# Shorter start and end of a hand-synchronised gated graph network kernel: split first load, reordered set-up, and last group finished by feature half

A Trainium2 kernel in raw Bass, reviewed for correctness before it was run.

## The reference

~~~python
import numpy as np
import jax
import jax.numpy as jnp
def _softmax(x, axis=-1):
    return jax.nn.softmax(x, axis=axis)
def _gelu(x):
    return jax.nn.gelu(x, approximate=True)
def _silu(x):
    return jax.nn.silu(x)
def _sigmoid(x):
    return jax.nn.sigmoid(x)
def _layernorm(x, axis=-1, eps=1e-05):
    m = jnp.mean(x, axis=axis, keepdims=True)
    v = jnp.var(x, axis=axis, keepdims=True)
    return (x - m) / jnp.sqrt(v + eps)
def _scatter_add(tgt, idx, src, axis=0):
    return tgt.at[idx].add(src)
def _segment_sum(src, seg, n):
    return jax.ops.segment_sum(src, seg, n)
kernel_name = 'mk_adj_preln_d1_adj_r2_3c8eb3'
def setup_inputs(seed: int=0):
    np.random.seed(seed)
    _w = jnp.asarray
    def _rec_inputs():
        import jax
        import jax.numpy as jnp
        _gk = jax.random.key(seed)
        x = 7.22e-05 + 1 * jax.random.normal(jax.random.fold_in(_gk, 1), (32, 256, 256), jnp.float32)
        _a = jax.random.bernoulli(jax.random.fold_in(_gk, 2), 0.015625, (256, 256))
        _a = jnp.logical_or(_a, jnp.swapaxes(_a, -1, -2))
        _a = jnp.logical_or(_a, jnp.eye(256, dtype=bool))
        _af = _a.astype(jnp.float32)
        _af = _af * jax.random.uniform(jax.random.fold_in(_gk, 3), (256, 256), jnp.float32, 0.05, 0.00390622)
        adj = _af
        return (x, adj)
    x, adj = _rec_inputs()
    def _L0_gnn_setup():
        import jax, jax.numpy as jnp
        import numpy as np
        B, N, D, T = (64, 128, 256, 3)
        def _lin(v, W, b):
            return jnp.einsum('...i,oi->...o', v, W) + b
        key = jax.random.key(seed)
        ks = jax.random.split(key, 12)
        s2 = 1.0 / np.sqrt(2 * D)
        s1 = 1.0 / np.sqrt(D)
        return {'x': jax.random.normal(ks[0], (B, N, D), jnp.float32), 'in_mat': jax.random.uniform(ks[1], (N, N), jnp.float32) / N, 'out_mat': jax.random.uniform(ks[2], (N, N), jnp.float32) / N, 'w3_w': jax.random.normal(ks[3], (D, 2 * D), jnp.float32) * s2, 'w3_b': jnp.zeros((D,), jnp.float32), 'u3_w': jax.random.normal(ks[4], (D, D), jnp.float32) * s1, 'u3_b': jnp.zeros((D,), jnp.float32), 'w4_w': jax.random.normal(ks[5], (D, 2 * D), jnp.float32) * s2, 'w4_b': jnp.zeros((D,), jnp.float32), 'w5_w': jax.random.normal(ks[6], (D, 2 * D), jnp.float32) * s2, 'w5_b': jnp.zeros((D,), jnp.float32), 'u5_w': jax.random.normal(ks[7], (D, D), jnp.float32) * s1, 'u5_b': jnp.zeros((D,), jnp.float32)}
    _L0_gnn_all = _L0_gnn_setup()
    _L0_gnn_in = {k: v for k, v in _L0_gnn_all.items() if k in ('w3_w', 'w3_b', 'u3_w', 'u3_b', 'w4_w', 'w4_b', 'w5_w', 'w5_b', 'u5_w', 'u5_b')}
    del _L0_gnn_all
    return {'x': x, 'adj': adj, 'L0_gnn_w3_w': _L0_gnn_in['w3_w'], 'L0_gnn_w3_b': _L0_gnn_in['w3_b'], 'L0_gnn_u3_w': _L0_gnn_in['u3_w'], 'L0_gnn_u3_b': _L0_gnn_in['u3_b'], 'L0_gnn_w4_w': _L0_gnn_in['w4_w'], 'L0_gnn_w4_b': _L0_gnn_in['w4_b'], 'L0_gnn_w5_w': _L0_gnn_in['w5_w'], 'L0_gnn_w5_b': _L0_gnn_in['w5_b'], 'L0_gnn_u5_w': _L0_gnn_in['u5_w'], 'L0_gnn_u5_b': _L0_gnn_in['u5_b']}
def reference(x, adj, L0_gnn_w3_w, L0_gnn_w3_b, L0_gnn_u3_w, L0_gnn_u3_b, L0_gnn_w4_w, L0_gnn_w4_b, L0_gnn_w5_w, L0_gnn_w5_b, L0_gnn_u5_w, L0_gnn_u5_b):
    import jax
    import jax.numpy as jnp
    def _L0_gnn_ref(x, in_mat, out_mat, w3_w, w3_b, u3_w, u3_b, w4_w, w4_b, w5_w, w5_b, u5_w, u5_b):
        import jax, jax.numpy as jnp
        import numpy as np
        B, N, D, T = (64, 128, 256, 3)
        def _lin(v, W, b):
            return jnp.einsum('...i,oi->...o', v, W) + b
        h = x
        for _ in range(T):
            a_in = jnp.einsum('nm,bmd->bnd', in_mat, h)
            a_out = jnp.einsum('nm,bmd->bnd', out_mat, h)
            av = jnp.concatenate([a_in, a_out], axis=-1)
            z = jax.nn.sigmoid(_lin(av, w3_w, w3_b) + _lin(h, u3_w, u3_b))
            r = jax.nn.sigmoid(_lin(av, w4_w, w4_b) + _lin(h, u3_w, u3_b))
            hv = jnp.tanh(_lin(av, w5_w, w5_b) + _lin(r * h, u5_w, u5_b))
            h = (1.0 - z) * h + z * hv
        return h
    h = jnp.maximum(_layernorm(x, axis=-1), 0.0)
    x = x + _L0_gnn_ref(h, adj, adj, L0_gnn_w3_w, L0_gnn_w3_b, L0_gnn_u3_w, L0_gnn_u3_b, L0_gnn_w4_w, L0_gnn_w4_b, L0_gnn_w5_w, L0_gnn_w5_b, L0_gnn_u5_w, L0_gnn_u5_b)
    return x
_drawn_inputs = setup_inputs
def setup_inputs(seed=0):
    import zlib
    import numpy as np
    out = dict(_drawn_inputs(seed))
    spreads = {'L0_gnn_w3_b': (0.0, 0.586),
     'L0_gnn_u3_b': (0.0, 0.511),
     'L0_gnn_w4_b': (0.0, 0.8),
     'L0_gnn_w5_b': (0.0, 0.1),
     'L0_gnn_u5_b': (0.0, 0.1)}
    factors = {'L0_gnn_w4_w': 6.146}
    for name, (base, spread) in spreads.items():
        noise = np.random.default_rng([zlib.crc32(name.encode()), seed]).standard_normal(out[name].shape)
        drawn = base * np.exp(spread * noise) if base else spread * noise
        out[name] = jnp.asarray(drawn.astype(out[name].dtype))
    for name, factor in factors.items():
        out[name] = (out[name] * factor).astype(out[name].dtype)
    return out
~~~

## The kernel before

This version passed the check below.

~~~python
from contextlib import ExitStack
import concourse.bass as bass
from concourse import mybir
F32 = mybir.dt.float32
F32R = mybir.dt.float32r
ALU = mybir.AluOpType
ACT = mybir.ActivationFunctionType
P = 128
EPS = 1e-5
ADJ, U3, W4, W5, W34, U5 = range(6)
def gnn_kernel(nc, x, adj, w3_w, w3_b, u3_w, u3_b, w4_w, w4_b, w5_w, w5_b, u5_w, u5_b, out):
    NBATCH, N, D = x.shape
    STEPS = 3
    GB = 512 // N
    ROWS = GB * N
    KC = D // P
    NCH = N // P
    RB = GB * NCH
    GROUPS = NBATCH // GB
    PAIRS = GROUPS // 2
    SEGS = 2 * STEPS
    LAST = PAIRS * SEGS - 1
    BK = 32
    BP = P // BK
    assert D == 256 and N == 256 and GROUPS % 2 == 0
    x_rows = x.rearrange("(g b) (p c) d -> g p b (c d)", b=GB, c=NCH)
    out_rows = out.rearrange("(g b) (p c) d -> g p b (c d)", b=GB, c=NCH)
    with ExitStack() as ctx:
        def sb(name, shape, dt=F32):
            return ctx.enter_context(nc.sbuf_tensor(name, shape, dt))
        def psum(name, shape):
            return ctx.enter_context(nc.psum_tensor(name, shape, F32))
        def sem(name):
            return ctx.enter_context(nc.semaphore(name))
        ident = sb("ident", [P, P])
        neg_half = sb("neg_half", [P, RB])
        warm = sb("warm", [P, 1])
        w_nat = {k: sb(f"{k}_nat", [P, KC, 2 * D]) for k in ("w3", "w4", "w5")}
        u_nat = {k: sb(f"{k}_nat", [P, KC, D]) for k in ("u3", "u5")}
        adj_nat = sb("adj_nat", [P, NCH, N])
        w_sum = {k: sb(f"{k}_sum", [P, KC, D]) for k in ("w3", "w4", "w5")}
        w_diff = sb("w_diff", [P, KC, D])
        mat_hi = sb("mat_hi", [P, 6, KC, D], F32R)
        mat_lo = sb("mat_lo", [P, 6, KC, D], F32R)
        bias_rows = sb("bias_rows", [5 * KC, P])
        bias_cols = sb("bias_cols", [P, 5 * KC])
        bias_z = sb("bias_z", [P, KC])
        bias_r = sb("bias_r", [P, KC])
        bias_h = sb("bias_h", [P, KC])
        x_in = [sb(f"x_in{q}", [P, RB, D]) for q in range(2)]
        x_keep = [sb(f"x_keep{q}", [P, RB, D]) for q in range(2)]
        normed = [sb(f"normed{q}", [P, RB, D]) for q in range(2)]
        nat_hi = [sb(f"nat_hi{q}", [P, RB, D], F32R) for q in range(2)]
        nat_lo = [sb(f"nat_lo{q}", [P, RB, D], F32R) for q in range(2)]
        hT = [sb(f"hT{q}", [P, KC, ROWS]) for q in range(2)]
        hT_hi = [sb(f"hT_hi{q}", [P, KC, ROWS], F32R) for q in range(2)]
        hT_lo = [sb(f"hT_lo{q}", [P, KC, ROWS], F32R) for q in range(2)]
        y_out = [sb(f"y_out{q}", [P, RB, D]) for q in range(2)]
        a_hi = sb("a_hi", [P, KC, ROWS], F32R)
        a_lo = sb("a_lo", [P, KC, ROWS], F32R)
        r = sb("r", [P, KC, ROWS])
        rh = sb("rh", [P, KC, ROWS])
        rh_hi = sb("rh_hi", [P, KC, ROWS], F32R)
        rh_lo = sb("rh_lo", [P, KC, ROWS], F32R)
        z = sb("z", [P, KC, ROWS])
        hv = sb("hv", [P, KC, ROWS])
        delta = sb("delta", [P, KC, ROWS])
        blocks = sb("blocks", [P, BP, KC, RB, BK])
        moved = sb("moved", [P, BP, KC, RB, BK])
        bounce = nc.dram_tensor("bounce", [P, BP, KC * RB * BK], F32, kind="Internal").ap()
        new_blocks = sb("new_blocks", [P, BP, KC, RB, BK])
        new_moved = sb("new_moved", [P, BP, KC, RB, BK])
        new_bounce = nc.dram_tensor("new_bounce", [P, BP, KC * RB * BK], F32, kind="Internal").ap()
        stats = sb("stats", [P, RB, 6])
        mean2 = sb("mean2", [P, RB])
        mdiff = sb("mdiff", [P, RB])
        msq = sb("msq", [P, RB])
        m2sum = sb("m2sum", [P, RB])
        var = sb("var", [P, RB])
        neg_mean = [sb(f"neg_mean{q}", [P, RB]) for q in range(2)]
        rstd = [sb(f"rstd{q}", [P, RB]) for q in range(2)]
        ps_a = psum("ps_a", [P, KC, ROWS])
        ps_r = psum("ps_r", [P, KC, ROWS])
        ps_h = psum("ps_h", [P, KC, ROWS])
        ps_t = psum("ps_t", [P, 2, ROWS])
        loaded = {k: sem(f"{k}_loaded") for k in ("adj", "u3", "w4", "w5", "w3", "u5")}
        b_loaded = sem("b_loaded")
        x_loaded = [sem("x_loaded_a"), sem("x_loaded_b")]
        y_free = [sem("y_free_a"), sem("y_free_b")]
        ident_zero = sem("ident_zero")
        ident_ready = sem("ident_ready")
        w_summed = sem("w_summed")
        mat_turned = sem("mat_turned")
        mat_hi_ready = sem("mat_hi_ready")
        mat_ready = sem("mat_ready")
        bias_turned = sem("bias_turned")
        bias_copied = sem("bias_copied")
        bias_ready = sem("bias_ready")
        tables_in = sem("tables_in")
        agg_done = sem("agg_done")
        r_pre_done = sem("r_pre_done")
        z_pre_done = sem("z_pre_done")
        hv_pre_done = sem("hv_pre_done")
        a_hi_ready = sem("a_hi_ready")
        a_split = sem("a_split")
        r_ready = sem("r_ready")
        z_ready = sem("z_ready")
        hv_ready = sem("hv_ready")
        rh_ready = sem("rh_ready")
        rh_hi_ready = sem("rh_hi_ready")
        rh_split = sem("rh_split")
        delta_ready = sem("delta_ready")
        zdelta_ready = sem("zdelta_ready")
        hT_new = sem("hT_new")
        hT_hi_ready = sem("hT_hi_ready")
        hT_split = sem("hT_split")
        blocks_ready = sem("blocks_ready")
        nat_hi_ready = sem("nat_hi_ready")
        nat_split = sem("nat_split")
        bounced = sem("bounced")
        moved_in = sem("moved_in")
        new_blocks_ready = sem("new_blocks_ready")
        new_bounced = sem("new_bounced")
        new_moved_in = sem("new_moved_in")
        new_hT_ready = sem("new_hT_ready")
        turned = sem("turned")
        stat_step = sem("stat_step")
        rstd_ready = sem("rstd_ready")
        centred = sem("centred")
        normed_ready = sem("normed_ready")
        new_nat_hi_ready = sem("new_nat_hi_ready")
        new_nat_split = sem("new_nat_split")
        y_ready = sem("y_ready")
        x_kept = [sem("x_kept_a"), sem("x_kept_b")]
        def seg(pair, j):
            return pair * SEGS + j
        def feature_chunk(t, k):
            return t[:, k, :].rearrange("p (b w i) -> p b w i", b=RB, i=BK)
        def moved_before(pair, j):
            return pair * (SEGS - 2) + j - 2
        def new_group(pair, j):
            return 2 * pair + (1 if j == 0 else 2)
        STAT_STEPS = 6
        def triple(pe, dst, st_hi, st_lo, mv_hi, mv_lo, first, last):
            pe.matmul(dst, st_hi, mv_hi, start=first, stop=False, skip_group_check=True)
            pe.matmul(dst, st_hi, mv_lo, start=False, stop=False, skip_group_check=True)
            return pe.matmul(dst, st_lo, mv_hi, start=False, stop=last, skip_group_check=True)
        def product(pe, dst, mat, o, mv_hi, mv_lo, k, first, last):
            cols = slice(o * P, (o + 1) * P)
            return triple(pe, dst[:, o, :], mat_hi[:, mat, k, cols], mat_lo[:, mat, k, cols],
                          mv_hi[:, k, :], mv_lo[:, k, :], first, last)
        def mat_bank(i):
            return (ps_r, ps_h, ps_t)[i // 2][:, i % 2, :].rearrange("p (k o) -> p k o", k=KC)
        def moved_chunk(k):
            return moved[:, :, k].rearrange("p q b f -> p b q f")
        def chunk(t, k):
            return t[:, :, k * P:(k + 1) * P].rearrange("p b (q f) -> p b q f", f=BK)
        def bits(t):
            return t.bitcast(F32)
        block = ctx.enter_context(nc.Block())
        @block.sync
        def _(sp):
            def batches(t):
                return t[:].rearrange("p (b c) d -> p b (c d)", b=GB)
            for q in range(2):
                sp.sem_inc(y_free[q], 16)
            sp.dma_start(batches(x_in[0]), x_rows[0]).then_inc(x_loaded[0], 16)
            sp.dma_start(adj_nat[:], adj.rearrange("(p c) m -> p c m", c=NCH)).then_inc(loaded["adj"], 16)
            for k, w, t in (("u3", u3_w, u_nat["u3"]), ("w4", w4_w, w_nat["w4"]), ("w5", w5_w, w_nat["w5"]),
                            ("w3", w3_w, w_nat["w3"]), ("u5", u5_w, u_nat["u5"])):
                sp.dma_start(t[:], w.rearrange("(c p) d -> p c d", p=P)).then_inc(loaded[k], 16)
            sp.dma_start(batches(x_in[1]), x_rows[1]).then_inc(x_loaded[1], 16)
            def load_next(pair, q):
                sp.wait_ge(x_kept[q], pair + 1)
                sp.dma_start(batches(x_in[q]), x_rows[2 * (pair + 1) + q]).then_inc(x_loaded[q], 16)
            def store(pair, q):
                sp.wait_ge(y_ready, 2 * pair + q + 1)
                sp.dma_start(out_rows[2 * pair + q], batches(y_out[q])).then_inc(y_free[q], 16)
            def move_blocks(s):
                for k in range(KC):
                    sp.wait_ge(blocks_ready, 2 * s + k + 1)
                    sp.dma_start(bounce[:, :, k * RB * BK:(k + 1) * RB * BK],
                                 blocks[:, :, k].rearrange("p w b f -> p w (b f)")).then_inc(bounced, 16)
                sp.wait_ge(bounced, 16 * KC * (s + 1))
                for w in range(BP):
                    sp.dma_start(moved[w * BK:(w + 1) * BK].rearrange("i q k b f -> i q (k b f)"),
                                 bounce.rearrange("(q i) w e -> w i q e", i=BK)[w]).then_inc(moved_in, 16)
            def bounce_new(group):
                sp.wait_ge(new_blocks_ready, group - 1)
                sp.dma_start(new_bounce, new_blocks[:].rearrange("p q k b i -> p q (k b i)")).then_inc(new_bounced, 16)
            def move_new(group):
                sp.wait_ge(new_bounced, 16 * (group - 1))
                for q in range(BP):
                    sp.dma_start(new_moved[q * BK:(q + 1) * BK].rearrange("f w k b i -> f w (k b i)"),
                                 new_bounce.rearrange("(w f) q e -> q f w e", f=BK)[q]).then_inc(new_moved_in, 16)
            def segment(pair, j, more=True):
                s, q = seg(pair, j), j % 2
                if j in (1, 2) and more:
                    load_next(pair, 1 - q)
                if j == 0 or j == SEGS - 1 and more:
                    move_new(new_group(pair, j))
                move_blocks(s - 1)
                if j >= SEGS - 2 and more:
                    bounce_new(2 * (pair + 1) + q)
                if j == SEGS - 1:
                    store(pair, 0)
                if j == 0:
                    store(pair - 1, 1)
            with sp.Fori(0, PAIRS - 1) as pair:
                for j in range(1, SEGS):
                    segment(pair, j)
                segment(pair + 1, 0)
            for j in range(1, SEGS):
                segment(PAIRS - 1, j, more=False)
            for b in range(GB):
                sp.wait_ge(y_ready, GROUPS + b)
                sp.dma_start(out_rows[GROUPS - 1][:, b], batches(y_out[1])[:, b]).then_inc(y_free[1], 16)
            sp.wait_ge(y_free[0], 16 * (PAIRS + 1))
            sp.wait_ge(y_free[1], 16 * (PAIRS + GB))
        @block.gpsimd
        def _(pool):
            nc.gpsimd.memset(ident[:], 0.0).then_inc(ident_zero, 1)
            pool.wait_ge(ident_zero, 1)
            nc.gpsimd.affine_select(out=ident[:], in_=ident[:], compare_op=ALU.not_equal, fill=1.0, base=0,
                                    pattern=[[-1, P]], channel_multiplier=1).then_inc(ident_ready, 1)
            nc.gpsimd.memset(neg_half[:], -0.5).then_inc(ident_ready, 1)
            pool.wait_ge(ident_ready, 2)
            with pool.Fori(0, PAIRS) as pair:
                for q in range(2):
                    pool.wait_ge(stat_step, (2 * pair + q + 1) * STAT_STEPS)
                    nc.gpsimd.tensor_tensor(rstd[q][:], var[:], neg_half[:], ALU.pow).then_inc(rstd_ready, 1)
        @block.tensor
        def _(pe):
            def turn_matrix(i, rows):
                for k in range(KC):
                    for o in range(KC):
                        t = pe.transpose(mat_bank(i)[:, k, o * P:(o + 1) * P], rows(o, k), ident[:])
                t.then_inc(mat_turned, 1)
            def turn_new(group, q):
                pe.wait_ge(normed_ready, group + 1)
                for k in range(KC):
                    for b in range(RB):
                        t = pe.transpose(ps_t[:, k, b * P:(b + 1) * P], normed[q][:, b, k * P:(k + 1) * P], ident[:])
                    t.then_inc(turned, 1)
            def turn_last():
                pe.wait_ge(new_hT_ready, 2 * 2)
                pe.wait_ge(hT_new, 2 * LAST + 2)
                for b in range(RB):
                    for k in range(KC):
                        at = (b % 2) * D + k * P
                        t = pe.transpose(ps_t[:, b // 2, at:at + P], hT[1][:, k, b * P:(b + 1) * P], ident[:])
                    if b % 2 == 1:
                        t.then_inc(turned, 1)
            def aggregate(pair, j, start):
                s, q = seg(pair, j), j % 2
                if start:
                    pe.wait_ge(mat_ready, ADJ + 1)
                    pe.wait_ge(bias_copied, 1)
                else:
                    pe.wait_ge(a_split, 2 * s)
                if j < 2:
                    pe.wait_ge(new_nat_split, 2 * pair + q + 1)
                for c in range(KC):
                    if j >= 2:
                        pe.wait_ge(nat_split, 2 * moved_before(pair, j) + c + 1)
                    cols = slice(c * P, (c + 1) * P)
                    for b in range(GB):
                        for m in range(NCH):
                            mm = triple(pe, ps_a[:, c, b * N:(b + 1) * N],
                                        nat_hi[q][:, b * NCH + m, cols], nat_lo[q][:, b * NCH + m, cols],
                                        mat_hi[:, ADJ, m, :], mat_lo[:, ADJ, m, :], m == 0, m == NCH - 1)
                    mm.then_inc(agg_done, 1)
            def segment(pair, j, tail=True):
                s, q = seg(pair, j), j % 2
                start = not tail
                if start:
                    aggregate(pair, j, start)
                    pe.wait_ge(w_summed, 2)
                    turn_matrix(W5, lambda o, k: w_sum["w5"][:, o, k * P:(k + 1) * P])
                    pe.wait_ge(mat_ready, U3 + 1)
                pe.wait_ge(hT_split, 2 * s + 2)
                for o in range(KC):
                    if tail:
                        pe.wait_ge(z_ready, 2 * (s - 1) + o + 1)
                    for k in range(KC):
                        if tail and (o, k) == (1,1):
                            aggregate(pair, j, start)
                        product(pe, ps_r, U3, o, hT_hi[q], hT_lo[q], k, k == 0, False)
                if start:
                    pe.wait_ge(mat_ready, W4 + 1)
                for k in range(KC):
                    pe.wait_ge(a_split, 2 * s + k + 1)
                    for o in range(KC):
                        mm = product(pe, ps_r, W4, o, a_hi, a_lo, k, False, k == KC - 1)
                        if k == KC - 1:
                            mm.then_inc(r_pre_done, 1)
                if tail:
                    pe.wait_ge(hv_ready, 2 * s)
                else:
                    pe.wait_ge(new_hT_ready, 2)
                    pe.wait_ge(w_summed, 4)
                    turn_matrix(W34, lambda o, k: w_diff[:, o, k * P:(k + 1) * P])
                    pe.wait_ge(loaded["u5"], 16)
                    turn_matrix(U5, lambda o, k: u_nat["u5"][:, o, k * P:(k + 1) * P])
                    pe.wait_ge(mat_ready, W5 + 1)
                for o in range(KC):
                    for k in range(KC):
                        product(pe, ps_h, W5, o, a_hi, a_lo, k, k == 0, False)
                if start:
                    pe.wait_ge(mat_ready, W34 + 1)
                for o in range(KC):
                    pe.wait_ge(r_ready, 2 * s + o + 1)
                    for k in range(KC):
                        mm = product(pe, ps_r, W34, o, a_hi, a_lo, k, False, k == KC - 1)
                    mm.then_inc(z_pre_done, 1)
                if start:
                    pe.wait_ge(mat_ready, U5 + 1)
                    turn_new(1, 1)
                for o in range(KC):
                    for k in range(KC):
                        if o == 0:
                            pe.wait_ge(rh_split, 2 * s + k + 1)
                        mm = product(pe, ps_h, U5, o, rh_hi, rh_lo, k, False, k == KC - 1)
                    mm.then_inc(hv_pre_done, 1)
            pe.wait_ge(ident_ready, 1)
            pe.wait_ge(b_loaded, 5 * 16)
            pe.transpose(ps_a[:, 0, 0:5 * KC], bias_rows[:], ident[0:5 * KC, 0:5 * KC]).then_inc(bias_turned, 1)
            pe.wait_ge(loaded["adj"], 16)
            turn_matrix(ADJ, lambda o, k: adj_nat[:, o, k:N:NCH])
            pe.wait_ge(loaded["u3"], 16)
            turn_matrix(U3, lambda o, k: u_nat["u3"][:, o, k * P:(k + 1) * P])
            turn_new(0, 0)
            pe.wait_ge(w_summed, 1)
            turn_matrix(W4, lambda o, k: w_sum["w4"][:, o, k * P:(k + 1) * P])
            segment(0, 0, tail=False)
            with pe.Fori(0, PAIRS - 1) as pair:
                for j in range(1, SEGS):
                    segment(pair, j)
                segment(pair + 1, 0)
            for j in range(1, SEGS):
                segment(PAIRS - 1, j)
            turn_last()
        @block.scalar
        def _(act):
            def split_new(group, q):
                act.wait_ge(normed_ready, group + 1)
                nc.scalar.activation(nat_hi[q][:], normed[q][:], ACT.Relu).then_inc(new_nat_hi_ready, 1)
            def take_first(group):
                for k in range(KC):
                    act.wait_ge(turned, 2 * group + k + 1)
                    nc.scalar.activation(hT_hi[group][:, k, :], ps_t[:, k, :], ACT.Relu).then_inc(hT_hi_ready, 1)
                    nc.scalar.activation(hT[group][:, k, :], ps_t[:, k, :], ACT.Relu).then_inc(new_hT_ready, 1)
            def take_new(s, q, group):
                act.wait_ge(new_moved_in, 16 * BP * (group - 1))
                act.wait_ge(blocks_ready, 2 * s)
                for k in range(KC):
                    moved_k = new_moved[:, :, k].rearrange("p w b i -> p b w i")
                    nc.scalar.activation(feature_chunk(hT_hi[q], k), moved_k, ACT.Relu).then_inc(hT_hi_ready, 1)
                    nc.scalar.activation(feature_chunk(hT[q], k), moved_k, ACT.Relu).then_inc(new_hT_ready, 1)
            def split_matrix(i):
                act.wait_ge(mat_turned, i + 1)
                nc.scalar.activation(mat_hi[:, i], mat_bank(i), ACT.Copy).then_inc(mat_hi_ready, 1)
            def keep_x(pair, q, s):
                act.wait_ge(a_split, 2 * s)
                act.wait_ge(normed_ready, 2 * pair + q + 1)
                act.wait_ge(x_loaded[q], 16 * (pair + 1))
                nc.scalar.activation(x_keep[q][:], x_in[q][:], ACT.Copy).then_inc(x_kept[q], 1)
            def centre(pair, q):
                act.wait_ge(x_loaded[q], 16 * (pair + 1))
                act.wait_ge(rstd_ready, 2 * pair + q + 1)
                for b in range(RB):
                    last = nc.scalar.activation(normed[q][:, b, :], x_in[q][:, b, :], ACT.Identity,
                                                bias=neg_mean[q][:, b:b + 1])
                last.then_inc(centred, 1)
            def scale(pair, q):
                act.wait_ge(centred, 2 * (pair - 1) + q + 1)
                for b in range(RB):
                    last = nc.scalar.activation(normed[q][:, b, :], normed[q][:, b, :], ACT.Copy,
                                                scale=rstd[q][:, b:b + 1])
                last.then_inc(normed_ready, 1)
            def segment(pair, j, tail=True, new=False, more=True):
                s, q = seg(pair, j), j % 2
                last_step = j in (0, SEGS - 1)
                if j in (1, 2):
                    keep_x(pair, 1 - q, s)
                for c in range(KC):
                    act.wait_ge(agg_done, 2 * s + c + 1)
                    nc.scalar.activation(a_hi[:, c, :], ps_a[:, c, :], ACT.Copy).then_inc(a_hi_ready, 1)
                if not tail:
                    split_matrix(W5)
                if tail and not last_step:
                    act.wait_ge(hT_new, 2 * s)
                    nc.scalar.activation(hT_hi[1 - q][:], hT[1 - q][:], ACT.Copy).then_inc(hT_hi_ready, 2)
                if tail and new:
                    split_new(new_group(pair, j), 1 - q)
                if j in (3, 4) and more:
                    centre(pair + 1, 1 - q)
                if tail:
                    act.wait_ge(rh_ready, 2 * s)
                for o in range(KC):
                    act.wait_ge(r_pre_done, 2 * s + o + 1)
                    nc.scalar.activation(r[:, o, :], ps_r[:, o, :], ACT.Sigmoid,
                                         bias=bias_r[:, o:o + 1]).then_inc(r_ready, 1)
                if not tail:
                    split_matrix(W34)
                    split_matrix(U5)
                for c in range(KC):
                    act.wait_ge(rh_ready, 2 * s + c + 1)
                    nc.scalar.activation(rh_hi[:, c, :], rh[:, c, :], ACT.Copy).then_inc(rh_hi_ready, 1)
                if j in (3, 4) and more:
                    scale(pair + 1, 1 - q)
                if tail and not last_step:
                    act.wait_ge(moved_in, 16 * BP * s)
                    for k in range(KC):
                        nc.scalar.activation(chunk(nat_hi[1 - q], k), moved_chunk(k),
                                             ACT.Copy).then_inc(nat_hi_ready, 1)
                if tail and new:
                    take_new(s, 1 - q, new_group(pair, j))
                if not tail:
                    split_new(1, 1)
                if tail:
                    act.wait_ge(zdelta_ready, 2 * s)
                for o in range(KC):
                    act.wait_ge(z_pre_done, 2 * s + o + 1)
                    nc.scalar.activation(z[:, o, :], ps_r[:, o, :], ACT.Sigmoid,
                                         bias=bias_z[:, o:o + 1]).then_inc(z_ready, 1)
                if not tail:
                    take_first(1)
                for o in range(KC):
                    act.wait_ge(hv_pre_done, 2 * s + o + 1)
                    nc.scalar.activation(hv[:, o, :], ps_h[:, o, :], ACT.Tanh,
                                         bias=bias_h[:, o:o + 1]).then_inc(hv_ready, 1)
            for i, b in enumerate((w3_b, u3_b, w4_b, w5_b, u5_b)):
                act.dma_start(bias_rows[i * KC:(i + 1) * KC, :], b.rearrange("(c p) -> c p", p=P)).then_inc(b_loaded, 16)
            act.wait_ge(ident_ready, 2)
            nc.scalar.activation(warm[:], neg_half[:, 0:1], ACT.Sigmoid).then_inc(tables_in, 1)
            split_matrix(ADJ)
            split_matrix(U3)
            split_new(0, 0)
            take_first(0)
            split_matrix(W4)
            act.wait_ge(bias_ready, 3)
            segment(0, 0, tail=False, new=True)
            with act.Fori(0, PAIRS - 1) as pair:
                for j in range(1, SEGS):
                    segment(pair, j, new=j == SEGS - 1)
                segment(pair + 1, 0, new=True)
            for j in range(1, SEGS):
                segment(PAIRS - 1, j, more=False)
        @block.vector
        def _(dve):
            def measure(group, pair, q):
                step = lambda n: group * STAT_STEPS + n
                dve.wait_ge(x_loaded[q], 16 * (pair + 1))
                for b in range(RB):
                    last = nc.vector.bn_stats(stats[:, b, :], x_in[q][:, b, :])
                last.then_inc(stat_step, 1)
                dve.wait_ge(stat_step, step(1))
                nc.vector.tensor_tensor(mean2[:], stats[:, :, 1], stats[:, :, 4], ALU.add)
                nc.vector.tensor_tensor(mdiff[:], stats[:, :, 1], stats[:, :, 4], ALU.subtract)
                nc.vector.tensor_tensor(m2sum[:], stats[:, :, 2], stats[:, :, 5], ALU.add).then_inc(stat_step, 1)
                dve.wait_ge(stat_step, step(2))
                nc.vector.tensor_tensor(msq[:], mdiff[:], mdiff[:], ALU.mult).then_inc(stat_step, 1)
                nc.vector.tensor_scalar(neg_mean[q][:], mean2[:], -0.5, None, ALU.mult).then_inc(stat_step, 1)
                dve.wait_ge(stat_step, step(4))
                nc.vector.tensor_scalar(msq[:], msq[:], 0.25, EPS, ALU.mult, ALU.add).then_inc(stat_step, 1)
                dve.wait_ge(stat_step, step(5))
                nc.vector.scalar_tensor_tensor(out=var[:], in0=m2sum[:], scalar=1.0 / D, in1=msq[:],
                                               op0=ALU.mult, op1=ALU.add).then_inc(stat_step, 1)
            def normalise(group, q):
                dve.wait_ge(rstd_ready, group + 1)
                for b in range(RB):
                    last = nc.vector.tensor_scalar(normed[q][:, b, :], x_in[q][:, b, :], neg_mean[q][:, b:b + 1],
                                                   rstd[q][:, b:b + 1], ALU.add, ALU.mult)
                last.then_inc(normed_ready, 1)
            def split_new(group, q):
                dve.wait_ge(normed_ready, group + 1)
                dve.wait_ge(new_nat_hi_ready, group + 1)
                nc.vector.scalar_tensor_tensor(out=nat_lo[q][:], in0=normed[q][:], scalar=0.0, in1=bits(nat_hi[q][:]),
                                               op0=ALU.max, op1=ALU.subtract).then_inc(new_nat_split, 1)
            def split_matrix(i):
                dve.wait_ge(mat_hi_ready, i + 1)
                nc.vector.tensor_tensor(mat_lo[:, i], mat_bank(i), bits(mat_hi[:, i]),
                                        ALU.subtract).then_inc(mat_ready, 1)
            def take_new(q, s, group):
                for k in range(KC):
                    dve.wait_ge(hT_hi_ready, 2 * s + k + 1)
                    dve.wait_ge(new_hT_ready, 2 * group + k + 1)
                    nc.vector.tensor_tensor(hT_lo[q][:, k, :], hT[q][:, k, :], bits(hT_hi[q][:, k, :]),
                                            ALU.subtract).then_inc(hT_split, 1)
            def make_delta(s, q, c):
                dve.wait_ge(hv_ready, 2 * s + c + 1)
                nc.vector.tensor_tensor(delta[:, c, :], hv[:, c, :], hT[q][:, c, :],
                                        ALU.subtract).then_inc(delta_ready, 1)
            def make_zdelta(s, c):
                dve.wait_ge(delta_ready, 2 * s + c + 1)
                nc.vector.tensor_tensor(delta[:, c, :], z[:, c, :], delta[:, c, :],
                                        ALU.mult).then_inc(zdelta_ready, 1)
            def make_state(s, q, c):
                dve.wait_ge(zdelta_ready, 2 * s + c + 1)
                nc.vector.tensor_tensor(hT[q][:, c, :], hT[q][:, c, :], delta[:, c, :],
                                        ALU.add).then_inc(hT_new, 1)
            def split_a(s, c):
                dve.wait_ge(a_hi_ready, 2 * s + c + 1)
                nc.vector.tensor_tensor(a_lo[:, c, :], ps_a[:, c, :], bits(a_hi[:, c, :]),
                                        ALU.subtract).then_inc(a_split, 1)
            def split_state(s, q):
                dve.wait_ge(hT_hi_ready, 2 * s + 2)
                nc.vector.tensor_tensor(hT_lo[q][:], hT[q][:], bits(hT_hi[q][:]), ALU.subtract).then_inc(hT_split, 2)
            def make_blocks(s, q, k):
                dve.wait_ge(hT_new, 2 * s + k + 1)
                nc.vector.transpose(blocks[:, :, k].rearrange("p w b f -> p b w f"),
                                    feature_chunk(hT[q], k)).then_inc(blocks_ready, 1)
            def make_new_blocks(group, q):
                dve.wait_ge(normed_ready, group + 1)
                dve.wait_ge(new_hT_ready, 2 * group)
                for k in range(KC):
                    last = nc.vector.transpose(new_blocks[:, :, k].rearrange("p q b i -> p b q i"),
                                               chunk(normed[q], k))
                last.then_inc(new_blocks_ready, 1)
            def take_state(s, q, n):
                dve.wait_ge(moved_in, 16 * BP * (s + 1))
                for k in range(KC):
                    dve.wait_ge(nat_hi_ready, 2 * n + k + 1)
                    nc.vector.tensor_tensor(chunk(nat_lo[q], k), moved_chunk(k), chunk(bits(nat_hi[q][:]), k),
                                            ALU.subtract).then_inc(nat_split, 1)
            def add_x(pair, q, s):
                dve.wait_ge(y_free[q], 16 * (pair + 1))
                dve.wait_ge(moved_in, 16 * BP * (s + 1))
                for k in range(KC):
                    last = nc.vector.tensor_tensor(chunk(y_out[q], k), moved_chunk(k), chunk(x_keep[q], k), ALU.add)
                last.then_inc(y_ready, 1)
            def add_x_last():
                dve.wait_ge(y_free[1], 16 * PAIRS)
                for b in range(GB):
                    dve.wait_ge(turned, 2 * 2 + b + 1)
                    nc.vector.tensor_tensor(y_out[1][:, NCH * b:NCH * (b + 1), :],
                                            ps_t[:, b, :].rearrange("p (c d) -> p c d", d=D),
                                            x_keep[1][:, NCH * b:NCH * (b + 1), :], ALU.add).then_inc(y_ready, 1)
            def segment(pair, j, tail=True, new=False, more=True):
                s, q = seg(pair, j), j % 2
                last_step = j in (0, SEGS - 1)
                if tail:
                    make_delta(s - 1, 1 - q, 0)
                    make_zdelta(s - 1, 0)
                    make_delta(s - 1, 1 - q, 1)
                    make_state(s - 1, 1 - q, 0)
                    make_zdelta(s - 1, 1)
                    make_blocks(s - 1, 1 - q, 0)
                    make_state(s - 1, 1 - q, 1)
                    split_a(s, 0)
                    make_blocks(s - 1, 1 - q, 1)
                    split_a(s, 1)
                else:
                    for c in range(KC):
                        split_a(s, c)
                    split_matrix(W5)
                    measure(1, 0, 1)
                    normalise(1, 1)
                if tail and not last_step:
                    split_state(s + 1, 1 - q)
                if tail and new:
                    split_new(new_group(pair, j), 1 - q)
                for c in range(KC):
                    dve.wait_ge(r_ready, 2 * s + c + 1)
                    nc.vector.tensor_tensor(rh[:, c, :], r[:, c, :], hT[q][:, c, :], ALU.mult).then_inc(rh_ready, 1)
                if not tail:
                    split_matrix(W34)
                    split_matrix(U5)
                for c in range(KC):
                    dve.wait_ge(rh_hi_ready, 2 * s + c + 1)
                    nc.vector.tensor_tensor(rh_lo[:, c, :], rh[:, c, :], bits(rh_hi[:, c, :]),
                                            ALU.subtract).then_inc(rh_split, 1)
                if not tail:
                    split_new(1, 1)
                if j in (2, 3) and more:
                    measure(2 * (pair + 1) + q, pair + 1, q)
                if j == SEGS - 2 and more:
                    make_new_blocks(2 * (pair + 1), q)
                if tail and not last_step:
                    take_state(s - 1, 1 - q, moved_before(pair, j + 1))
                elif tail:
                    add_x(pair if j else pair - 1, 1 - q, s - 1)
                if new:
                    take_new(1 - q, s + 1, new_group(pair, j))
                if j == SEGS - 1 and more:
                    make_new_blocks(2 * (pair + 1) + 1, q)
            def sum_halves(k):
                dve.wait_ge(loaded[k], 16)
                nc.vector.tensor_tensor(w_sum[k][:], w_nat[k][:, :, 0:D], w_nat[k][:, :, D:2 * D],
                                        ALU.add).then_inc(w_summed, 1)
            measure(0, 0, 0)
            dve.wait_ge(bias_turned, 1)
            nc.vector.tensor_copy(bias_cols[:], ps_a[:, 0, 0:5 * KC]).then_inc(bias_copied, 1)
            dve.wait_ge(bias_copied, 1)
            b_w3, b_u3, b_w4, b_w5, b_u5 = (bias_cols[:, i * KC:(i + 1) * KC] for i in range(5))
            nc.vector.tensor_tensor(bias_z[:], b_w3, b_u3, ALU.add).then_inc(bias_ready, 1)
            nc.vector.tensor_tensor(bias_r[:], b_w4, b_u3, ALU.add).then_inc(bias_ready, 1)
            nc.vector.tensor_tensor(bias_h[:], b_w5, b_u5, ALU.add).then_inc(bias_ready, 1)
            normalise(0, 0)
            split_matrix(ADJ)
            split_matrix(U3)
            sum_halves("w4")
            split_new(0, 0)
            sum_halves("w5")
            take_new(0, 0, 0)
            sum_halves("w3")
            split_matrix(W4)
            dve.wait_ge(w_summed, 3)
            nc.vector.tensor_tensor(w_diff[:], w_sum["w3"][:], w_sum["w4"][:], ALU.subtract).then_inc(w_summed, 1)
            segment(0, 0, tail=False, new=True)
            with dve.Fori(0, PAIRS - 1) as pair:
                for j in range(1, SEGS):
                    segment(pair, j, new=j == SEGS - 1)
                segment(pair + 1, 0, new=True)
            for j in range(1, SEGS):
                segment(PAIRS - 1, j, more=False)
            for c in range(KC):
                make_delta(LAST, 1, c)
                make_zdelta(LAST, c)
                make_state(LAST, 1, c)
            add_x_last()
_INS = ["x", "adj", "L0_gnn_w3_w", "L0_gnn_w3_b", "L0_gnn_u3_w", "L0_gnn_u3_b", "L0_gnn_w4_w", "L0_gnn_w4_b",
        "L0_gnn_w5_w", "L0_gnn_w5_b", "L0_gnn_u5_w", "L0_gnn_u5_b"]
def kernel(**inputs):
    import numpy as _np
    import concourse.bacc as _bacc
    from concourse import mybir as _mybir
    from concourse.bass_utils import run_bass_kernel_spmd as _run
    nc = _bacc.Bacc("TRN2", target_bir_lowering=False, num_devices=1)
    arrays, args = {}, []
    for name in _INS:
        a = _np.ascontiguousarray(inputs[name])
        arrays[f"in_{name}"] = a
        args.append(nc.dram_tensor(f"in_{name}", a.shape, _mybir.dt.from_np(a.dtype), kind="ExternalInput").ap())
    x = inputs["x"]
    args.append(nc.dram_tensor("out_x", x.shape, _mybir.dt.from_np(_np.dtype("float32")), kind="ExternalOutput").ap())
    gnn_kernel(nc, *args)
    r = _run(nc, [arrays], core_ids=[0])
    return r.results[0]["out_x"]
~~~

## The change

The change trims the latency exposed before the steady loop and after it. At the start, the first group's input arrives as two DMAs, so statistics on the first batch begin early. The bias transpose also moves behind the first two matrix transposes, and normalisation and the state split move ahead of work that is needed later. At the end, the final state update, transpose, residual add and store are pipelined by feature half, so one half is transposed and stored while the other is still being computed.

~~~diff
--- before.py
+++ after.py
@@ -24,8 +24,9 @@
     BP = P // BK
     assert D == 256 and N == 256 and GROUPS % 2 == 0
     x_rows = x.rearrange("(g b) (p c) d -> g p b (c d)", b=GB, c=NCH)
     out_rows = out.rearrange("(g b) (p c) d -> g p b (c d)", b=GB, c=NCH)
+    last_rows = out.rearrange("(g b) (p c) d -> g p b c d", b=GB, c=NCH)[GROUPS - 1]
     with ExitStack() as ctx:
         def sb(name, shape, dt=F32):
             return ctx.enter_context(nc.sbuf_tensor(name, shape, dt))
         def psum(name, shape):
@@ -84,8 +85,9 @@
         ps_h = psum("ps_h", [P, KC, ROWS])
         ps_t = psum("ps_t", [P, 2, ROWS])
         loaded = {k: sem(f"{k}_loaded") for k in ("adj", "u3", "w4", "w5", "w3", "u5")}
         b_loaded = sem("b_loaded")
+        x0_first = sem("x0_first")
         x_loaded = [sem("x_loaded_a"), sem("x_loaded_b")]
         y_free = [sem("y_free_a"), sem("y_free_b")]
         ident_zero = sem("ident_zero")
         ident_ready = sem("ident_ready")
@@ -163,9 +165,10 @@
             def batches(t):
                 return t[:].rearrange("p (b c) d -> p b (c d)", b=GB)
             for q in range(2):
                 sp.sem_inc(y_free[q], 16)
-            sp.dma_start(batches(x_in[0]), x_rows[0]).then_inc(x_loaded[0], 16)
+            sp.dma_start(batches(x_in[0])[:, 0], x_rows[0][:, 0]).then_inc(x0_first, 16)
+            sp.dma_start(batches(x_in[0])[:, 1:], x_rows[0][:, 1:]).then_inc(x_loaded[0], 16)
             sp.dma_start(adj_nat[:], adj.rearrange("(p c) m -> p c m", c=NCH)).then_inc(loaded["adj"], 16)
             for k, w, t in (("u3", u3_w, u_nat["u3"]), ("w4", w4_w, w_nat["w4"]), ("w5", w5_w, w_nat["w5"]),
                             ("w3", w3_w, w_nat["w3"]), ("u5", u5_w, u_nat["u5"])):
                 sp.dma_start(t[:], w.rearrange("(c p) d -> p c d", p=P)).then_inc(loaded[k], 16)
@@ -211,13 +214,15 @@
                     segment(pair, j)
                 segment(pair + 1, 0)
             for j in range(1, SEGS):
                 segment(PAIRS - 1, j, more=False)
-            for b in range(GB):
-                sp.wait_ge(y_ready, GROUPS + b)
-                sp.dma_start(out_rows[GROUPS - 1][:, b], batches(y_out[1])[:, b]).then_inc(y_free[1], 16)
+            for k in range(KC):
+                sp.wait_ge(y_ready, GROUPS + k)
+                for b in range(GB):
+                    sp.dma_start(last_rows[:, b, :, k * P:(k + 1) * P],
+                                 y_out[1][:, NCH * b:NCH * (b + 1), k * P:(k + 1) * P]).then_inc(y_free[1], 16)
             sp.wait_ge(y_free[0], 16 * (PAIRS + 1))
-            sp.wait_ge(y_free[1], 16 * (PAIRS + GB))
+            sp.wait_ge(y_free[1], 16 * (PAIRS + GB * KC))
         @block.gpsimd
         def _(pool):
             nc.gpsimd.memset(ident[:], 0.0).then_inc(ident_zero, 1)
             pool.wait_ge(ident_zero, 1)
@@ -243,15 +248,13 @@
                         t = pe.transpose(ps_t[:, k, b * P:(b + 1) * P], normed[q][:, b, k * P:(k + 1) * P], ident[:])
                     t.then_inc(turned, 1)
             def turn_last():
                 pe.wait_ge(new_hT_ready, 2 * 2)
-                pe.wait_ge(hT_new, 2 * LAST + 2)
-                for b in range(RB):
-                    for k in range(KC):
-                        at = (b % 2) * D + k * P
-                        t = pe.transpose(ps_t[:, b // 2, at:at + P], hT[1][:, k, b * P:(b + 1) * P], ident[:])
-                    if b % 2 == 1:
-                        t.then_inc(turned, 1)
+                for k in range(KC):
+                    pe.wait_ge(hT_new, 2 * LAST + k + 1)
+                    for b in range(RB):
+                        t = pe.transpose(ps_t[:, k, b * P:(b + 1) * P], hT[1][:, k, b * P:(b + 1) * P], ident[:])
+                    t.then_inc(turned, 1)
             def aggregate(pair, j, start):
                 s, q = seg(pair, j), j % 2
                 if start:
                     pe.wait_ge(mat_ready, ADJ + 1)
@@ -322,14 +325,14 @@
                             pe.wait_ge(rh_split, 2 * s + k + 1)
                         mm = product(pe, ps_h, U5, o, rh_hi, rh_lo, k, False, k == KC - 1)
                     mm.then_inc(hv_pre_done, 1)
             pe.wait_ge(ident_ready, 1)
-            pe.wait_ge(b_loaded, 5 * 16)
-            pe.transpose(ps_a[:, 0, 0:5 * KC], bias_rows[:], ident[0:5 * KC, 0:5 * KC]).then_inc(bias_turned, 1)
             pe.wait_ge(loaded["adj"], 16)
             turn_matrix(ADJ, lambda o, k: adj_nat[:, o, k:N:NCH])
             pe.wait_ge(loaded["u3"], 16)
             turn_matrix(U3, lambda o, k: u_nat["u3"][:, o, k * P:(k + 1) * P])
+            pe.wait_ge(b_loaded, 5 * 16)
+            pe.transpose(ps_a[:, 0, 0:5 * KC], bias_rows[:], ident[0:5 * KC, 0:5 * KC]).then_inc(bias_turned, 1)
             turn_new(0, 0)
             pe.wait_ge(w_summed, 1)
             turn_matrix(W4, lambda o, k: w_sum["w4"][:, o, k * P:(k + 1) * P])
             segment(0, 0, tail=False)
@@ -448,12 +451,17 @@
             for j in range(1, SEGS):
                 segment(PAIRS - 1, j, more=False)
         @block.vector
         def _(dve):
-            def measure(group, pair, q):
+            def measure(group, pair, q, first=False):
                 step = lambda n: group * STAT_STEPS + n
-                dve.wait_ge(x_loaded[q], 16 * (pair + 1))
+                if first:
+                    dve.wait_ge(x0_first, 16)
+                else:
+                    dve.wait_ge(x_loaded[q], 16 * (pair + 1))
                 for b in range(RB):
+                    if first and b == NCH:
+                        dve.wait_ge(x_loaded[q], 16)
                     last = nc.vector.bn_stats(stats[:, b, :], x_in[q][:, b, :])
                 last.then_inc(stat_step, 1)
                 dve.wait_ge(stat_step, step(1))
                 nc.vector.tensor_tensor(mean2[:], stats[:, :, 1], stats[:, :, 4], ALU.add)
@@ -529,15 +537,13 @@
                 dve.wait_ge(moved_in, 16 * BP * (s + 1))
                 for k in range(KC):
                     last = nc.vector.tensor_tensor(chunk(y_out[q], k), moved_chunk(k), chunk(x_keep[q], k), ALU.add)
                 last.then_inc(y_ready, 1)
-            def add_x_last():
-                dve.wait_ge(y_free[1], 16 * PAIRS)
-                for b in range(GB):
-                    dve.wait_ge(turned, 2 * 2 + b + 1)
-                    nc.vector.tensor_tensor(y_out[1][:, NCH * b:NCH * (b + 1), :],
-                                            ps_t[:, b, :].rearrange("p (c d) -> p c d", d=D),
-                                            x_keep[1][:, NCH * b:NCH * (b + 1), :], ALU.add).then_inc(y_ready, 1)
+            def add_x_last(k):
+                dve.wait_ge(turned, 2 * 2 + k + 1)
+                cols = slice(k * P, (k + 1) * P)
+                nc.vector.tensor_tensor(y_out[1][:, :, cols], ps_t[:, k, :].rearrange("p (b f) -> p b f", f=P),
+                                        x_keep[1][:, :, cols], ALU.add).then_inc(y_ready, 1)
             def segment(pair, j, tail=True, new=False, more=True):
                 s, q = seg(pair, j), j % 2
                 last_step = j in (0, SEGS - 1)
                 if tail:
@@ -588,21 +594,21 @@
             def sum_halves(k):
                 dve.wait_ge(loaded[k], 16)
                 nc.vector.tensor_tensor(w_sum[k][:], w_nat[k][:, :, 0:D], w_nat[k][:, :, D:2 * D],
                                         ALU.add).then_inc(w_summed, 1)
-            measure(0, 0, 0)
+            measure(0, 0, 0, first=True)
+            normalise(0, 0)
             dve.wait_ge(bias_turned, 1)
             nc.vector.tensor_copy(bias_cols[:], ps_a[:, 0, 0:5 * KC]).then_inc(bias_copied, 1)
             dve.wait_ge(bias_copied, 1)
             b_w3, b_u3, b_w4, b_w5, b_u5 = (bias_cols[:, i * KC:(i + 1) * KC] for i in range(5))
             nc.vector.tensor_tensor(bias_z[:], b_w3, b_u3, ALU.add).then_inc(bias_ready, 1)
             nc.vector.tensor_tensor(bias_r[:], b_w4, b_u3, ALU.add).then_inc(bias_ready, 1)
             nc.vector.tensor_tensor(bias_h[:], b_w5, b_u5, ALU.add).then_inc(bias_ready, 1)
-            normalise(0, 0)
             split_matrix(ADJ)
-            split_matrix(U3)
             sum_halves("w4")
             split_new(0, 0)
+            split_matrix(U3)
             sum_halves("w5")
             take_new(0, 0, 0)
             sum_halves("w3")
             split_matrix(W4)
@@ -614,13 +620,17 @@
                     segment(pair, j, new=j == SEGS - 1)
                 segment(pair + 1, 0, new=True)
             for j in range(1, SEGS):
                 segment(PAIRS - 1, j, more=False)
-            for c in range(KC):
-                make_delta(LAST, 1, c)
-                make_zdelta(LAST, c)
-                make_state(LAST, 1, c)
-            add_x_last()
+            dve.wait_ge(y_free[1], 16 * PAIRS)
+            make_delta(LAST, 1, 0)
+            make_zdelta(LAST, 0)
+            make_delta(LAST, 1, 1)
+            make_state(LAST, 1, 0)
+            make_zdelta(LAST, 1)
+            make_state(LAST, 1, 1)
+            for k in range(KC):
+                add_x_last(k)
 _INS = ["x", "adj", "L0_gnn_w3_w", "L0_gnn_w3_b", "L0_gnn_u3_w", "L0_gnn_u3_b", "L0_gnn_w4_w", "L0_gnn_w4_b",
         "L0_gnn_w5_w", "L0_gnn_w5_b", "L0_gnn_u5_w", "L0_gnn_u5_b"]
 def kernel(**inputs):
     import numpy as _np
~~~

## The check

The check is the build for the chip, then a run in the instruction-level simulator with its race detector on. The run must end, and the outputs must be finite and agree with the reference within bounds. The ways it can end:

A. it passes
B. a data race: two accesses to the same memory (SBUF, PSUM or DRAM) that nothing orders, a PSUM bank conflict among them
C. a semaphore race: a wait that different increments can meet, or an increment or clear that is not ordered with a wait and can change what the wait sees
D. deadlock or hang: instructions wait on each other for ever, whether the build finds the cycle, the simulator stops, or the run times out
E. NaN or inf turns up in an output or on the way
F. wrong values: finite, but they differ from the reference by more than the check allows
G. a read of memory that was never written or still holds another tile's data, or an access out of bounds
H. the build refuses the kernel: no space, an operand or instruction that the hardware rules do not allow, or a check of the builder such as low-precision accumulation
I. the chip stops the program with an error

## The review, before the run

Sizes: GB=2, KC=2, NCH=2, RB=4, GROUPS=16, PAIRS=8, LAST=47.

**Split load of `x_in[0]`.**
- The first DMA fills blocks 0–1 and signals `x0_first`. The second fills blocks 2–3 and signals `x_loaded[0]`.
- `measure(..., first=True)` waits for `x0_first` before b=0, and for `x_loaded[0]` at `b == NCH`, which is 2. Every block is loaded before its `bn_stats`.
- `normalise(0, 0)` follows on the same engine.
- Of the two load semaphores, ScalarE's `keep_x` waits only for `x_loaded[0]`. It also has `act.wait_ge(normed_ready, 2 * pair + q + 1)`. That increment comes from a VectorE instruction issued after both load waits, so the first half is ordered transitively.
- The next load into the buffer waits on `x_kept`, which follows `keep_x`. `x_loaded[0]` still gets 16 per trip, so later thresholds hold.

**Set-up order.**
- PE now runs ADJ, U3, then the bias transpose. None of these waits on VectorE, so VectorE's wait on `bias_turned` cannot close a cycle. `normalise` needs only the Pool power op.
- The bias result is in `ps_a` bank 0. `aggregate` still waits `bias_copied` before overwriting it.
- `mat_ready` is still raised in the order ADJ, U3, W4, and `w_summed` in the order w4, w5, w3, diff.
- `split_new(0, 0)` now precedes `split_matrix(U3)`, so aggregation can start before U3 is split. Aggregation writes only `ps_a`, and of the matrices it reads only ADJ. U3 was turned into `ps_r` bank 1, and PE writes there again only after `pe.wait_ge(mat_ready, U3 + 1)`.
- `neg_mean[0]` and `rstd[0]` are ordered by `rstd_ready`, raised after `stat_step` reaches 6.

**Tail state update.**
- The sequence is delta0, zdelta0, delta1, state0, zdelta1, state1, the same interleaving that `segment` uses.
- Thresholds 95 and 96 on `hv_ready`, `delta_ready` and `zdelta_ready` come up in that order.

**`turn_last` (least trusted place).**
- k=0 waits `hT_new` ≥ 95, raised by `make_state(LAST, 1, 0)`. k=1 waits for 96. While PE reads `hT[1][:, 0]`, VectorE writes only `hT[1][:, 1]`.
- Half k goes wholly to `ps_t[:, k, :]`, one 512-column fp32 bank. VectorE reads bank 0 while PE writes bank 1, so there is no bank collision.
- `new_hT_ready` ≥ 4 still protects the last ScalarE reads of `ps_t`.
- `turned` is 4 after the two `turn_new` calls, then 5 and 6. `add_x_last(k)` waits exactly those values.

**Layout.**
- Block b of half k is at columns `b*P` of bank k. `"p (b f) -> p b f"` gives [128, 4, 128], matching `y_out[1][:, :, cols]` and `x_keep[1][:, :, cols]`.
- `last_rows[:, b, :, cols]` is [128, 2, 128] with row p·2+c, the same mapping as `out_rows`. Four stores cover both batches and both halves once each.
- Only one operand of the add is in PSUM.

**Stores.**
- `y_ready` is 15 after the ordinary groups, then 16 and 17. SP waits `GROUPS + k`, the same values.
- Half-0 stores read columns 0–127 while VectorE writes 128–255, so the bytes are disjoint. The unordered half-stores interleave in DRAM without overlap. `move_blocks` already has this strided pattern, with `blocks[:, :, k]` and `bounce` written per k, and it passed.
- `y_free[1]` starts at 16 and seven stores take it to 128 = `16 * PAIRS`. That wait now precedes the tail and still precedes every `y_out[1]` write of the tail. Four final DMAs take it to 192 = `16 * (PAIRS + GB * KC)`. No partial value is waited on while they are in flight.

**Numerics and space.** The arithmetic is unchanged. One semaphore is added and no memory.

Every changed edge closes. What remains is a strided-overlap judgement by the race detector, or an ordering missed in set-up.

Chances: A 93%, B 3%, C 1%, D 1%, E 0.3%, F 0.7%, G 0.4%, H 0.5%, I 0.1%.

Forecast: A

## The result

The version passed the check.

## Which parts matter

Each of these was run through the same check:

- the change without its part at lines 167 to 219 (from `sp.dma_start(batches(x_in[0]), x_rows[0]).then_inc(x_loaded[0], 16)`) of the kernel before: deadlocked ("DeadlockException: Deadlock detected! / simulate(): machine quiescent with 48 timeline(s) still parked — deadlock: /   core 0 I-1681: parked on SemWait { wait: SyncWait { sync_type: semaphore, id: 152, ant_name: Some("normed_ready"), wait_mode: sem_ge_imm, wait_value: Some(1), wait_reg: None }, receive_overhead_ns: 8 }")
- the change without its part at lines 247 to 327 (from `pe.wait_ge(hT_new, 2 * LAST + 2)`) of the kernel before: failed with a data race ("PsumBankConflict: PSUM bank conflict (core 0): DVE READ(ps_a) and the earlier PE WRITE(ps_a) both use PSUM bank 0, partitions 0-31, and nothing orders them: the earlier instruction is PE instruction #10 and engine DVE is only synchronized with PE instructions through #1. Two engines may not access one 2048-byte PSUM bank within the same 32-partition quadrant at the same time, reads included and whether or not their bytes overlap (here partitions 0-127 on PE and 0-127 on DVE): the bank is one single-ported RAM per partition and the hardware does not arbit")

## Why

The version passed, so the run ended without a race and with values inside the bounds. The two runs with a part left out both fail in the set-up, which shows two edges there that carry weight.

**The split first load.** `x_in[0]` is now filled by two DMAs with a semaphore each. `measure` waits `dve.wait_ge(x0_first, 16)` before block 0 and `dve.wait_ge(x_loaded[q], 16)` at `b == NCH`, which is block 2. ScalarE's `keep_x` waits only for `x_loaded[0]`, but it also waits `act.wait_ge(normed_ready, 2 * pair + q + 1)`. VectorE raises that after both load waits, so the first half is covered indirectly.

The run without lines 167 to 219 restores the single load (and the old final stores, which it never reaches), so nothing increments `x0_first`. In code order, `measure(0, 0, 0, first=True)` opens the vector program with that wait. `normalise(0, 0)`, which raises `normed_ready`, follows it. PE's `turn_new(0, 0)` and ScalarE's `split_new(0, 0)` wait for `normed_ready` at 1. The tool reports one instruction parked on exactly that wait and does not name its engine. VectorE waits for an increment that no longer exists, and the others wait for VectorE.

**The moved bias transpose.** VectorE waits `dve.wait_ge(bias_turned, 1)` and then reads `ps_a[:, 0, 0:5 * KC]`. This is safe because exactly one transpose writes that bank before the copy, and `aggregate` waits `bias_copied` before writing it again.

The run without lines 247 to 327 undoes the deletion of the old transpose but keeps the inserted one, because the insertion lies after line 331. PE then transposes the biases twice. Counting PE instructions, the old transpose is #1, ADJ is #2 to #5, U3 is #6 to #9, and the new transpose is #10. The message names #10 as the conflicting write and says VectorE is synchronised only through #1. A wait for 1 is met by the first increment, and the second write is then unordered against the copy.

**U3 split later.** PE writes `ps_r` next in the U3 products, after `pe.wait_ge(mat_ready, U3 + 1)`. The aggregation ahead of them writes only `ps_a`, and of `mat_hi` and `mat_lo` it reads only the ADJ part.

**The tail by halves.** `hT_new` is 94 before the tail. PE waits `2 * LAST + k + 1`, which is 95 and then 96, and reads `hT[1][:, k]` only after that half is final. Half k goes to bank k of `ps_t`, and `turned` goes from 4 to 5 and 6, which `add_x_last(k)` waits for. So VectorE can read bank 0 while PE writes bank 1.

Waiting for 95 in both halves would let PE read half 1 before its last add (not run). Keeping the old `turn_last`, which placed two row blocks in each bank, under the new add would give permuted values (not run). The second ablation restored that code too but failed earlier, so it says nothing about it.

**Stores.** `y_ready` is 15, then 16 and 17, matching `GROUPS + k`. `y_free[1]` reaches 128 after seven stores, and four more bring it to 192, which is `16 * (PAIRS + GB * KC)`.

The runs do not test the tail or the U3 order in isolation. Those rest on the code and on the pass of the whole. No timing is shown, so the gain in speed is open.

## On a chip

No chip run is shown, and neither is any timing. Two of the rules that the orderings follow are in the Trainium skill: its "DMA: Bandwidth & Descriptors" page says that only the full 16 means a DMA's data has landed, and its "PSUM — Partial Sum Buffer" page says that two engines on one bank and quadrant at the same time raise an error. Whether the hardware timing exposes anything else is not settled by anything shown.

## The review in hindsight

The forecast was right. Two steps decided it for the set-up. The first was following the half-load into ScalarE: "That increment comes from a VectorE instruction issued after both load waits, so the first half is ordered transitively." The second was checking that the moved bias transpose cannot form a cycle and that `aggregate` still waits for `bias_copied`. The failing runs fall in the same two places but on neighbouring edges: VectorE's own wait on `x0_first`, and `bias_turned`, which orders the bias transpose before its copy.

The review named `turn_last` as the least trusted place. The counts it gave for the tail (95 and 96, 5 and 6, 128 and 192) agree with the code. The two partial runs neither exercise nor contradict them, because both failed in the set-up.

One point could have been stated more sharply. The bias copy is safe because only one increment of `bias_turned`, and one write of `ps_a`, precedes it. The review gave the later guard, `bias_copied`, but did not spell out this uniqueness, and the second run shows that it matters.

## What to carry to other kernels

When a change splits a load or moves a producer, check that each new wait has its increment and that the producer exists exactly once. A missing increment stopped the run, and a duplicate producer met the wait early and left its second write unordered. When a consumer waits on only one of two load semaphores, find the later semaphore that implies the other. Give each half of a split transfer its own semaphore if either half is consumed early; the Trainium skill's "DMA: Bandwidth & Descriptors" page explains that two DMAs in flight on one semaphore can meet a wait before the first has landed.
